# A change to a kernel

A Trainium2 kernel in raw Bass. Each change is traced through the code before it is run; then its result is given, and at the end why.

## The inputs

From the reference program:

~~~python
kernel_name = 'mk_gnn_preln_d2_gnn_r8_4a36c8'
~~~

The reference program's inputs, by name, type and shape:

~~~text
x: float32 [6250, 128]
src: int32 [100000]
dst: int32 [100000]
edge_type_16: int32 [100000]
L0_gnn_basis1: float32 [8, 128, 128]
L0_gnn_w_comp1: float32 [16, 8]
L0_gnn_loop_w1: float32 [128, 128]
L0_gnn_bias1: float32 [128]
L0_gnn_basis2: float32 [8, 128, 128]
L0_gnn_w_comp2: float32 [16, 8]
L0_gnn_loop_w2: float32 [128, 128]
L0_gnn_bias2: float32 [128]
L1_gnn_W1: float32 [128, 128]
L1_gnn_a1_src: float32 [4, 32]
L1_gnn_a1_dst: float32 [4, 32]
L1_gnn_b1: float32 [128]
L1_gnn_g1: float32 [128]
L1_gnn_beta1: float32 [128]
L1_gnn_W2: float32 [128, 128]
L1_gnn_a2_src: float32 [4, 32]
L1_gnn_a2_dst: float32 [4, 32]
L1_gnn_b2: float32 [128]
L1_gnn_g2: float32 [128]
L1_gnn_beta2: float32 [128]
~~~

## The kernel

This version passes the check below. Parts that the changes do not touch are left out, as marked.

~~~python
import concourse.bass as bass
from concourse import mybir
from contextlib import ExitStack
N = 6250
E = 100000
D = 128
NR = 16
NBAS = 8
P = 128
NW = 49
NPAD = NW * P
LASTROWS = N - (NW - 1) * P
RF = 112
TPR = 7
RL = TPR * P
NT = RF * TPR
NS = 832
CH = 32
NC = NS // CH
CW = 136
GR = 96
SR = 64
TG = 64
NSG = 16
BIG = 1.0e30
EPS = 1e-5
class Tok:
    def __init__(self, eng, fn, after):
        self.eng, self.fn, self.after = eng, fn, after
        self.sem = None
        self.load = False
        self.value = None
        self.needed = False
class Queue:
    def __init__(self):
        self.ops = {k: [] for k in "vatgs"}
        self.dma_count = {}
        self.chained = "vag"
    def do(self, eng, fn, *after, alone=False):
        t = Tok(eng, fn, [a for a in after if a is not None])
        if eng in self.chained and not alone:
            t.after += [x for x in self.ops[eng][-1:] if x.sem is None and not x.load]
        self.ops[eng].append(t)
        for a in t.after:
            a.needed = True
        return t
    def dma(self, eng, fn, sem, *after):
        t = self.do(eng, fn, *after, alone=True)
        t.sem = sem
        self.dma_count[sem] = self.dma_count.get(sem, 0) + 16
        t.value = self.dma_count[sem]
        return t
    def number(self):
        for ops in self.ops.values():
            n = 0
            for t in ops:
                if t.sem is None and t.needed:
                    n += 1
                    t.value = n
    def emit(self, eng, e, sems, dsems):
        seen = {}
        for t in self.ops[eng]:
# ... lines 63 to 68 left out
            ins = t.fn(e)
            if t.sem is not None:
                ins.then_inc(dsems[t.sem], 16)
            elif t.needed:
                ins.then_inc(sems[eng], 1)
def build(nc, I, out, dbg=None):
    f32 = mybir.dt.float32
    i32 = mybir.dt.int32
    ALU = mybir.AluOpType
    ACT = mybir.ActivationFunctionType
    q = Queue()
    ctx = ExitStack()
    with ctx:
        def sb(name, shape, dt=f32):
            return ctx.enter_context(nc.sbuf_tensor(name, shape, dt))
        Tt = [nc.dram_tensor(f"Ttab{l}", [NR * NPAD, D], f32).ap() for l in range(2)]
        T2 = [nc.dram_tensor(f"Gtab{l}", [NPAD, 132], f32).ap() for l in range(2)]
        X1D = nc.dram_tensor("X1D", [NPAD, D], f32).ap()
        AC = sb("AC", [P, 50 * CW])
        XW = sb("XW", [P, 50 * CW])
        Gr = sb("Gr", [P, GR * CW])
        Sr = sb("Sr", [P, SR * P])
        SRC = sb("SRC", [P, NS], i32)
        GID = sb("GID", [P, NS], i32)
        DL = sb("DL", [P, NS])
        DST = sb("DST", [P, NS])
        IL = sb("IL", [P, NS])
        OFF = sb("OFF", [1, NS], i32)
        OFT = sb("OFT", [1, NS], i32)
        OF3 = sb("OF3", [1, NS], i32)
        flag = sb("flag", [1, 1], i32)
        CONT = sb("CONT", [1, NS + 1])
        PFR = sb("PFR", [1, NS])
        PBR = sb("PBR", [1, NS])
        ident = sb("ident", [P, P])
        iota = sb("iota", [P, P])
        ones = sb("ones", [P, P])
        negs = sb("negs", [1, 4])
        hn = sb("hn", [P, 2, P])
        hT = sb("hT", [P, 2, P])
        lw = [sb(f"lw{l}", [P, P]) for l in range(2)]
        rb = [sb(f"rb{l}", [P, P]) for l in range(2)]
# ... lines 111 to 123 left out
        rstd = sb("rstd", [P, NW])
        nb = sb("nb", [P, NW])
# ... lines 126 to 132 left out
        LL = sb("LL", [1, 132])
        FF = sb("FF", [1, 132])
        PF = sb("PF", [1, 132])
        PB = sb("PB", [1, 132])
        ST = sb("ST", [1, 132])
        SB = sb("SB", [1, 132])
        CC = sb("CC", [1, 2, P])
        r2 = sb("r2", [1, 2, 4])
        l2 = sb("l2", [1, 2, 4])
        fa = sb("fa", [1, 4])
        sm = sb("sm", [P, 16])
        B = [ctx.enter_context(nc.psum_tensor(f"B{i}", [P, 512], f32)) for i in range(8)]
        esem = {k: ctx.enter_context(nc.semaphore(f"done_{k}")) for k in "vatgs"}
        dsem = {}
        def dma_sem(name):
            dsem[name] = ctx.enter_context(nc.semaphore(name))
            return name
        sg = [dma_sem(f"gather{i}") for i in range(NSG)]
        c_ones = q.do("g", lambda e: e.memset(ones[:, :], 1.0))
        c_id0 = q.do("g", lambda e: e.memset(ident[:, :], 0.0))
        c_ident = q.do("g", lambda e: e.affine_select(
            out=ident[:, :], in_=ident[:, :], compare_op=ALU.not_equal, fill=1.0, base=0,
            pattern=[[-1, P]], channel_multiplier=1), c_id0)
        c_iota = q.do("g", lambda e: e.iota(iota[:, :], pattern=[[1, P]], base=0, channel_multiplier=0,
                                            allow_small_or_imprecise_dtypes=True))
# ... lines 158 to 162 left out
        acw = AC[:, :].rearrange("p (w c) -> p w c", c=CW)
        xww = XW[:, :].rearrange("p (w c) -> p w c", c=CW)
        FL = RL
# ... lines 166 to 175 left out
        dF, sF, gF, lF, tF = flat[4:9]
# ... lines 177 to 193 left out
        REST = E - (RF - 1) * RL
# ... lines 195 to 202 left out
        m_x = q.do("v", lambda e: e.memset(acw[:, NW - 1, 0:D], 0.0))
# ... lines 204 to 206 left out
        par = {}
        def load(eng, name, dst, src):
            par[name] = q.dma(eng, lambda e: e.dma_start(dst, src), dma_sem(f"p_{name}"))
        def row(ap):
            return ap.partition_broadcast(P)
        def col(ap):
            return ap.rearrange("(p a) -> p a", a=1)
        bas = [XW[:, 4096 + l * 1024:4096 + (l + 1) * 1024] for l in range(2)]
# ... lines 215 to 227 left out
        Wd = [nc.dram_tensor(f"Wrel{l}", [NR, P, P], f32).ap() for l in range(2)]
# ... lines 229 to 264 left out
        t_wall = [None, None]
        def layer_stats(src, *after):
            ts = [q.do("v", lambda e, w=w: e.bn_stats(st6[:, w, :], src(w)), *after, alone=True) for w in range(NW)]
            for w in range(NW):
                t = q.do("v", lambda e, w=w: e.bn_aggr(mv[:, w, :], st6[:, w, :]), ts[w], alone=True)
            t = q.do("v", lambda e: e.tensor_scalar(out=rstd[:, :], in0=mv[:, :, 1], scalar1=EPS, scalar2=None, op0=ALU.add), t)
            t = q.do("a", lambda e: e.sqrt(rstd[:, :], rstd[:, :]), t)
            t = q.do("v", lambda e: e.reciprocal(rstd[:, :], rstd[:, :]), t)
            return q.do("v", lambda e: e.scalar_tensor_tensor(out=nb[:, :], in0=mv[:, :, 0], scalar=-1.0, in1=rstd[:, :], op0=ALU.mult, op1=ALU.mult), t)
        mix()
        t_stats = layer_stats(lambda w: acw[:, w, 0:D], ld_x)
# ... lines 276 to 281 left out
        def flat3(x):
            return x.rearrange("p (b e) -> p b e", b=TPR)
# ... lines 284 to 296 left out
        s_const, s_ready, s_row, s_rank, s_sc, s_back = (
            ctx.enter_context(nc.semaphore(f"sort_{n}")) for n in ("const", "ready", "row", "rank", "scatter", "back"))
        SRT = [nc.dram_tensor(f"sorted{k}", [RF * RL + 1, 1], i32).ap() for k in range(3)]
# ... lines 300 to 336 left out
        def rows(e):
            flagged = e.alloc_register("unsorted")
            e.reg_load(flagged, flag[0:1, 0:1])
            with e.If_ne(flagged, 0):
                with e.Fori(0, RF - 1) as r:
                    e.wait_ge(s_ready, 1)
                    e.sem_clear(s_ready)
                    e.dma_start(f_db.bitcast(i32), i_dst[bass.ds(r * RL, RL)].partition_broadcast(RF)).then_inc(s_row, 16)
                e.wait_ge(s_ready, 1)
                e.sem_clear(s_ready)
                e.dma_start(f_db[:, 0:REST].bitcast(i32), i_dst[(RF - 1) * RL:E].partition_broadcast(RF)).then_inc(s_row, 16)
            return e.nop()
        def reorder(e):
            flagged = e.alloc_register("unsorted")
            e.reg_load(flagged, flag[0:1, 0:1])
            with e.If_ne(flagged, 0):
# ... lines 353 to 361 left out
                with e.Fori(0, RL) as j:
# ... lines 363 to 365 left out
                    for k in range(3):
                        e.indirect_dma_start(out=SRT[k][0:RF * RL, :], out_offset=bass.IndirectOffsetOnAxis(ap=f_one[:, 0:1], axis=0),
                                             in_=f_one[:, 1 + k:2 + k], in_offset=None).then_inc(s_sc, 16)
                    e.drain()
                e.dma_start(SRT[1][RF * RL:RF * RL + 1, :], fdi[RF - 1:RF, RL - 1:RL]).then_inc(s_sc, 16)
                e.wait_ge(s_sc, 16 * (3 * RL + 1))
                for t, k, o in ((fsi, 0, 0), (fdi, 1, 0), (fri, 2, 0), (fni, 1, 1)):
                    e.dma_start(t, SRT[k][o:o + RF * RL, :].rearrange("(p j) a -> p (j a)", j=RL)).then_inc(s_back, 16)
                e.wait_ge(s_back, 64)
            return e.nop()
        q.do("s", rows, t_flag)
        t_rank = q.do("v", rank, t_flag)
        t_sorted = q.do("g", reorder, t_flag, t_flag)
        HS = NS // 2
        hsl = [slice(0, HS), slice(HS, NS)]
        tabs = {}
        def split(k, src_i, src_f):
            ti, th, tl = spi, spb[2 * k], spb[2 * k + 1]
            a = q.do("v", lambda e: e.tensor_scalar(out=ti, in0=src_i, scalar1=7, scalar2=7, op0=ALU.arith_shift_right, op1=ALU.arith_shift_left), t_sorted)
            b = q.do("v", lambda e: e.tensor_copy(th, ti), a)
            return q.do("v", lambda e: e.tensor_tensor(tl, src_f, th, ALU.subtract), b)
        def tables():
            t_dF = q.do("v", lambda e: e.tensor_copy(dF, fdi), t_sorted)
            t_sF = q.do("v", lambda e: e.tensor_copy(sF, fsi))
            t_gF = q.do("v", lambda e: e.tensor_copy(gF, fri))
            t_tF = q.do("v", lambda e: e.tensor_copy(tF, fni))
            t_lF = q.do("v", lambda e: e.tensor_tensor(lF, dF, tF, ALU.not_equal), t_tF)
            wfi = small[:, 0:14].bitcast(i32)
            wff = small[:, 14:28]
            cin, cs, ce, wb = small[:, 28:35], small[:, 35:42], small[:, 42:49], small[:, 49:56]
# ... lines 396 to 406 left out
            lastsel = q.do("g", lambda e: e.affine_select(
                out=small[:, 62:63], in_=ones[0:RF, 0:1], compare_op=ALU.not_equal, fill=BIG, base=-(RF - 1),
                pattern=[[0, 1]], channel_multiplier=1), t_cs)
            t_ce = q.do("v", lambda e: e.tensor_tensor(ce[:, 6:7], ce[:, 6:7], small[:, 62:63], ALU.max), t_cs, lastsel)
            yield
            pm = []
            for b in range(TPR):
                t1 = q.do("v", lambda e, b=b: e.tensor_scalar(
                    out=selt, in0=iosS[0:RF, :], scalar1=cs[:, b:b + 1], scalar2=None, op0=ALU.is_ge), t_ce, c_ios)
                pm.append(q.do("v", lambda e, b=b: e.scalar_tensor_tensor(
                    out=Pm[:, b, :], in0=iosS[0:RF, :], scalar=ce[:, b:b + 1], in1=selt, op0=ALU.is_lt, op1=ALU.mult), t1))
                yield
            yield
            sp = [split(0, fdi, dF), split(1, fsi, sF)]
            lb = spb[4]
            c1 = q.do("v", lambda e: e.tensor_copy(lb, lF), t_lF)
            t_gF = q.do("v", lambda e: e.scalar_tensor_tensor(out=gF, in0=gF, scalar=float(NPAD), in1=sF, op0=ALU.mult, op1=ALU.add))
            gid3 = GID[:, 0:NT].rearrange("p (t b) -> p b t", b=TPR)
            for b0, b1 in ((0, 4), (4, TPR)):
                for b in range(b0, b1):
                    mm = q.do("t", lambda e, b=b, b0=b0: e.transpose(B[7][:, (b - b0) * RF:(b - b0 + 1) * RF], flat3(gF)[:, b, :], ident[0:RF, 0:RF]),
                              t_gF, tabs.get("b7"), c_ident, t_rs)
                tabs["GID"] = tabs["b7"] = q.do("a", lambda e, b0=b0, b1=b1: e.copy(
                    gid3[:, b0:b1, :], B[7][:, 0:(b1 - b0) * RF].rearrange("p (b t) -> p b t", b=b1 - b0)), mm)
            s1 = q.do("v", lambda e: e.tensor_scalar(out=sli, in0=sli, scalar1=TG - 1, scalar2=None, op0=ALU.bitwise_and), c_sli)
            t_slb = q.do("v", lambda e: e.tensor_copy(slb[:, 0:TPR], sli), s1)
            w1 = q.do("v", lambda e: e.tensor_scalar(out=wbi, in0=wb, scalar1=1024.0, scalar2=None, op0=ALU.add), t_wb)
            w2 = q.do("v", lambda e: e.tensor_scalar(out=wbi, in0=wbi, scalar1=7, scalar2=7, op0=ALU.arith_shift_right, op1=ALU.arith_shift_left), w1)
            w3 = q.do("v", lambda e: e.tensor_copy(wb2[:, 0:7], wbi), w2)
            w4 = q.do("v", lambda e: e.tensor_scalar(out=wbf, in0=wb, scalar1=1024.0, scalar2=None, op0=ALU.add), w3)
            w5 = q.do("v", lambda e: e.tensor_tensor(wb2[:, 7:14], wbf, wb2[:, 0:7], ALU.subtract), w4)
            yield
            def select(parts, evac, *after):
                ev = None
                for h in range(2):
                    mm = None
                    for n, lhs in enumerate(parts):
                        for b in range(TPR):
                            mm = q.do("t", lambda e, b=b, h=h, lhs=lhs, n=n: e.matmul(
                                B[7][:, 0:HS], lhs(b), Pm[:, b, h * HS:(h + 1) * HS],
                                start=(n == 0 and b == 0), stop=(n == len(parts) - 1 and b == TPR - 1)),
                                tabs.get("b7"), pm[b], *after)
                    ev = tabs["b7"] = evac(h, mm)
                return ev
            def f3(x):
                return lambda b: flat3(x)[:, b, :]
            def wpart(k):
                return lambda b: wb2[:, k + b:k + b + 1].to_broadcast([RF, P])
            tabs["DST"] = select([f3(spb[0]), f3(spb[1])], lambda h, mm: q.do(
                "a", lambda e: e.copy(DST[:, hsl[h]], B[7][:, 0:HS]), mm), sp[0])
            yield
            def w_evac(h, mm):
                t = q.do("v", lambda e: e.scalar_tensor_tensor(out=DL[:, hsl[h]], in0=B[7][:, 0:HS], scalar=-1024.0,
                                                               in1=iosS[:, hsl[h]], op0=ALU.add, op1=ALU.add), mm, c_ios)
                t2 = q.do("v", lambda e: e.tensor_scalar(out=PFR[0:1, hsl[h]], in0=DL[0:1, hsl[h]], scalar1=float(NW),
                                                         scalar2=float(CW), op0=ALU.min, op1=ALU.mult), t)
                q.do("v", lambda e: e.tensor_copy(OFF[0:1, hsl[h]], PFR[0:1, hsl[h]]), t2)
                t3 = q.do("v", lambda e: e.tensor_scalar(out=OF3[0:1, hsl[h]], in0=DL[0:1, hsl[h]], scalar1=float(NW),
                                                         scalar2=12.0, op0=ALU.min, op1=ALU.mult), t)
                q.do("v", lambda e: e.scalar_tensor_tensor(out=DL[:, hsl[h]], in0=DL[:, hsl[h]], scalar=-float(P),
                                                           in1=DST[:, hsl[h]], op0=ALU.mult, op1=ALU.add), t3, tabs["DST"])
                return t
            tabs["OFF"] = select([wpart(0), wpart(7)], w_evac, w5)
            tabs["DL"] = q.ops["v"][-1]
            yield
            tabs["OFT"] = select([lambda b: slb[:, b:b + 1].to_broadcast([RF, P])], lambda h, mm: q.do(
                "a", lambda e: e.mul(OFT[0:1, hsl[h]], B[7][0:1, 0:HS], float(P)), mm), t_slb)
            yield "early"
            tabs["SRC"] = select([f3(spb[2]), f3(spb[3])], lambda h, mm: q.do(
                "a", lambda e: e.copy(SRC[:, hsl[h]], B[7][:, 0:HS]), mm), sp[1])
            yield
            tabs["IL"] = select([f3(lb)], lambda h, mm: q.do("a", lambda e: e.copy(IL[:, hsl[h]], B[7][:, 0:HS]), mm), c1)
            yield
            kl = PBR
            t_kl = None
            for h in range(2):
                mm = q.do("t", lambda e, h=h: e.matmul(B[7][0:1, 0:HS], ident[:, P - 1:P], DST[:, hsl[h]], start=True, stop=True),
                          tabs["b7"], tabs["DST"], c_ident)
                t_kl = tabs["b7"] = q.do("a", lambda e, h=h: e.copy(kl[0:1, hsl[h]], B[7][0:1, 0:HS]), mm)
            yield
            t1 = q.do("v", lambda e: e.memset(CONT[:, :], -BIG))
            t2 = q.do("v", lambda e: e.tensor_tensor(PFR[:, :], kl[:, :], DST[0:1, :], ALU.not_equal), t_kl, tabs["DST"])
            t3 = q.do("v", lambda e: e.tensor_tensor(CONT[:, 1:NS], kl[:, 0:NS - 1], DST[0:1, 1:NS], ALU.not_equal), t1)
            t3 = q.do("v", lambda e: e.tensor_scalar(out=CONT[:, 1:NS], in0=CONT[:, 1:NS], scalar1=-BIG, scalar2=None, op0=ALU.mult), t3)
            t4 = q.do("v", lambda e: e.scalar_tensor_tensor(out=PBR[:, :], in0=PFR[:, :], scalar=-BIG, in1=CONT[:, 1:NS + 1], op0=ALU.mult, op1=ALU.add), t3, t2)
            tabs["rows"] = q.do("v", lambda e: e.scalar_tensor_tensor(out=PFR[:, :], in0=PFR[:, :], scalar=-BIG, in1=CONT[:, 0:NS], op0=ALU.mult, op1=ALU.add), t4)
            for l in range(2):
                for k, n in enumerate(("as", "ad")):
                    a0 = q.do("v", lambda e, l=l, k=k: e.tensor_scalar(out=ab[:, l, 4 * k:4 * k + 4], in0=hm[:, :], scalar1=acol[:, l, k:k + 1],
                                                                       scalar2=None, op0=ALU.mult), par[n + str(l + 1)], c_hm)
                a1 = q.do("t", lambda e, l=l: e.transpose(B[7][:, 0:P], wx[l][:, 0:P], ident[:, :]), par[f"wx{l + 1}"], c_ident, tabs["b7"])
                a2 = q.do("a", lambda e, l=l: e.copy(wt[:, l, :], B[7][:, 0:P]), a1)
                a3 = q.do("t", lambda e, l=l: e.matmul(B[7][:, 0:8], wt[:, l, :], ab[:, l, :], start=True, stop=True), a2, a0)
                tabs["b7"] = q.do("a", lambda e, l=l: e.copy(wx[l][:, P:CW], B[7][:, 0:8]), a3)
# ... lines 501 to 504 left out
        hn_read = [None, None]
        hT_read = [None, None]
        bT_read = [None, None]
        def transposed(w, t_h):
            j = w % 2
            a = q.do("t", lambda e: e.transpose(B[5 + j][:, 0:P], hn[:, j, :], ident[:, :]), t_h, bT_read[j], c_ident)
            hn_read[j] = a
            bT_read[j] = q.do("v", lambda e: e.tensor_copy(hT[:, j, :], B[5 + j][:, 0:P]), a, hT_read[j], alone=True)
            return bT_read[j]
        gtok = []
        def tile(t, tab, *after):
            n = len(gtok)
            gtok.append(q.dma("g", lambda e: e.indirect_dma_start(
                out=Gr[:, t % TG * P:(t % TG + 1) * P], out_offset=None, in_=tab[:, :],
                in_offset=bass.IndirectOffsetOnAxis(ap=GID[:, t:t + 1], axis=0)),
                sg[n % NSG], gtok[n - NSG] if n >= NSG else None, *after))
        def gather(s, tab, idx, width, *after):
            n = len(gtok)
            gtok.append(q.dma("g", lambda e: e.indirect_dma_start(
                out=Gr[:, (s % GR) * CW:(s % GR) * CW + width], out_offset=None, in_=tab[:, :],
                in_offset=bass.IndirectOffsetOnAxis(ap=idx[:, s:s + 1], axis=0)),
                sg[n % NSG], gtok[n - NSG] if n >= NSG else None, *after))
        vregs = {}
        pregs = {}
        def load_offs(eng, regs, key, tab, s0, n, *after):
            def fn(e):
                if key not in regs:
                    regs[key] = [e.alloc_register(f"{eng}{key}_{j}") for j in range(n)]
                return e.reg_load(regs[key], tab[0:1, s0:s0 + n])
            t = q.do(eng, fn, *after, alone=True)
            t.load = True
            return t
        def off(e, regs, key, j, top):
            return e.snap(regs[key][j], min_val=0, max_val=top)
        def sel(s):
            return Sr[:, (s % SR) * P:(s % SR + 1) * P]
        s_tb = [dma_sem(f"tb{j}") for j in range(3)]
        TB = [Sr[:, j * 2048:(j + 1) * 2048] for j in range(3)]
        last_acc = None
        s_x2 = dma_sem("x2")
        maketab = tables()
        early = False
        before = []
        for L in range(2):
            n = str(L + 1)
            bfree = [None] * 5
            tb_written = [None] * 3
            n5 = 0
            ready = {}
            for w in range(-1, NW):
                if w + 1 < NW:
                    w1, j = w + 1, (w + 1) % 2
                    if L == 0:
                        th = q.do("a", lambda e, w1=w1, j=j: e.activation(
                            hn[:, j, :], acw[:, w1, 0:D], ACT.Relu, bias=nb[:, w1:w1 + 1], scale=rstd[:, w1:w1 + 1]),
                            t_stats, hn_read[j], alone=True)
                    else:
                        th = q.do("a", lambda e, w1=w1, j=j: e.activation(hn[:, j, :], acw[:, w1, 0:D], ACT.Relu), last_acc, hn_read[j], alone=True)
                    ready[w1] = transposed(w1, th)
                if w < 0:
                    continue
                j = w % 2
                evs = []
                for k in range(5):
                    bk = n5 % 5
                    n5 += 1
                    if k < 4:
                        mm = q.do("t", lambda e, k=k, j=j, bk=bk, L=L: e.matmul(
                            B[bk][:, :], hT[:, j, :], XW[:, L * 2048 + k * 512:L * 2048 + (k + 1) * 512], start=True, stop=True),
                            ready[w], bfree[bk], t_wall[L], *(before if w == 0 else []))
                        tbw = TB[w % 3][:, k * 512:(k + 1) * 512]
                        if k % 2 == 0:
                            ev = q.do("a", lambda e, tbw=tbw, bk=bk: e.copy(tbw, B[bk][:, :]), mm, tb_written[w % 3], alone=True)
                        else:
                            ev = q.do("v", lambda e, tbw=tbw, bk=bk: e.tensor_copy(tbw, B[bk][:, :]), mm, tb_written[w % 3], alone=True)
                        evs.append(ev)
                    else:
                        hT_read[j] = mm = q.do("t", lambda e, j=j, L=L, bk=bk: e.matmul(B[bk][:, 0:P], hT[:, j, :], lw[L][:, :], start=True, stop=True),
                                               ready[w], bfree[bk], par["lw" + n], par["rb" + n])
                        ev = q.do("v", lambda e, w=w, L=L, bk=bk: e.tensor_tensor(acw[:, w, 0:D], B[bk][:, 0:P], rb[L][:, :], ALU.add), mm, alone=True)
                    bfree[bk] = ev
                t_init = ev
                tb_written[w % 3] = q.dma("s", lambda e, w=w, L=L: e.dma_start(
                    Tt[L].rearrange("(r n) o -> n r o", r=NR)[w * P:(w + 1) * P, :, :],
                    TB[w % 3].rearrange("p (r o) -> p r o", r=NR)), s_tb[w % 3], *evs)
                if L == 0 and w >= 1 and not early:
                    early = next(maketab) == "early"
            if L == 0:
                while not early:
                    early = next(maketab) == "early"
                more = maketab
                t_tables = [tabs["GID"], tabs["DL"], tabs["OFF"], tabs["OFT"]]
            else:
                X0 = XW[:, 0:NW * P].rearrange("p (w f) -> p w f", f=P)
                m_x = q.do("v", lambda e: e.memset(X0[:, NW - 1, :], 0.0), hT_read[0], hT_read[1])
                q.dma("s", lambda e: e.dma_start(
                    X0[:, 0:NW - 1, :], I["x"][0:(NW - 1) * P, :].rearrange("(w p) f -> p w f", p=P)), s_x2, hT_read[0], hT_read[1])
                ld_x2 = q.dma("s", lambda e: e.dma_start(X0[0:LASTROWS, NW - 1, :], I["x"][(NW - 1) * P:N, :]), s_x2, m_x)
                more = iter(())
                t_tables = []
            mains = {}
            accs = {}
            built = {}
            LOOK, LAG = 8, 2
            for s in range(-LOOK, NS + LAG):
                sn = s + LOOK
                if sn < NT:
                    tile(sn, Tt[L], mains.get(sn - TG + NS - NT), *(tb_written + before + t_tables if sn == 0 else []))
                if sn < NS:
                    built[sn] = q.do("v", lambda e, sn=sn: e.tensor_scalar(
                        out=sel(sn), in0=iota[:, :], scalar1=DL[:, sn:sn + 1], scalar2=None, op0=ALU.is_equal),
                        mains.get(sn - SR), *(tb_written + t_tables + [c_iota, last_acc, t_init] if sn == 0 else []), alone=True)
                if 0 <= s < NS:
                    bk = s % 4
                    if s % 16 == 0:
                        load_offs("t", pregs, s % 32 // 16, OFT, s, 16, tabs["OFT"])
                    def main(e, s=s, bk=bk):
                        o = off(e, pregs, s % 32 // 16, s % 16, (TG - 1) * P)
                        return e.matmul(B[bk][:, 0:P], sel(s), Gr[:, bass.ds(o, P)], start=True, stop=True)
                    mains[s] = q.do("t", main, built[s], gtok[L * NT + min(s, NT - 1)], accs.get(s - 4), *([x for x in bfree if x] if s < 4 else []))
                sa = s - LAG
                if sa >= 0:
                    if sa % 16 == 0:
                        load_offs("v", vregs, sa % 32 // 16, OFF, sa, 16, tabs["OFF"])
                    def add(e, s=sa, bk=sa % 4):
                        a = AC[:, bass.ds(off(e, vregs, s % 32 // 16, s % 16, NW * CW), P)]
                        return e.tensor_tensor(a, a, B[bk][:, 0:P], ALU.add)
                    accs[sa] = q.do("v", add, mains[sa], accs.get(sa - 1), t_init if sa == 0 else None, alone=True)
                    if sa % 16 == 8:
                        next(more, None)
            for _ in more:
                pass
            last_acc = accs[NS - 1]
            before = [last_acc]
        X1 = Gr[:, 0:NW * P].rearrange("p (w f) -> p w f", f=P)
        t_x1 = []
        for k in range(7):
            t_x1.append(q.do("v", lambda e, k=k: e.scalar_tensor_tensor(
                out=X1[:, 7 * k:7 * k + 7, :], in0=acw[:, 7 * k:7 * k + 7, 0:D], scalar=0.0, in1=X0[:, 7 * k:7 * k + 7, :],
                op0=ALU.max, op1=ALU.add), ld_x2, last_acc, m_x, alone=True))
        s_x1 = dma_sem("x1")
        st_x1 = q.dma("s", lambda e: e.dma_start(X1D.rearrange("(w p) f -> p w f", p=P), X1), s_x1, t_x1[-1])
        t_stats = layer_stats(lambda w: X1[:, w, :], t_x1[-1])
        s_t2 = dma_sem("t2")
        s_x3 = dma_sem("x3")
# ... lines 650 to 652 left out
        OT = Gr[:, 0:NPAD]
        TM = Sr[:, 0:NW * P]
# ... lines 655 to 660 left out
        CK = [(4 * k, min(4 * k + 4, NW)) for k in range(13)]
        final = []
        t_hT = {}
        for L in range(2):
# ... lines 665 to 667 left out
            xws = {}
            def project(w, lhsT, *after, L=L, bfree=bfree, t2w=t2w, xws=xws):
                bk = w % 3
                mm = q.do("t", lambda e: e.matmul(B[bk][:, 0:CW], lhsT, wx[L][:, :], start=True, stop=True),
# ... lines 672 to 712 left out
            def G3(c, a, b):
                o = (c * CH) % GR
                return Gr[:, o * CW:(o + CH) * CW].rearrange("p (s c) -> p s c", c=CW)[:, :, a:b]
            def prep(c, L=L, st=st, mains=mains, start=start, m_r=m_r, t_a3=t_a3):
                c0 = c * CH
                for s in range(c0, c0 + CH):
# ... lines 719 to 724 left out
                            st["built"][s] = q.do("v", lambda e, s=s: e.tensor_scalar(
                                out=sel(s), in0=iota[:, :], scalar1=DL[:, s:s + 1], scalar2=None, op0=ALU.is_equal),
                                mains.get(s - SR), *(start if s == 0 else []), alone=s > 0)
# ... lines 728 to 748 left out
                            def fn(e, g=g, j=j):
                                m = 4 * g + j
                                return e.matmul(B[5][:, 12 * m:12 * m + 12], sts[:, g % 2, j * P:(j + 1) * P],
                                                A3[:, bass.ds(off(e, pregs, g // 4, 4 * (g % 4) + j, 12 * NW), 12)], start=True, stop=True)
# ... lines 753 to 799 left out
                st["R"] = q.do("v", lambda e: e.tensor_copy(llv[:, :, 0], stv[:, :, 32]), tb, t6)
# ... lines 801 to 827 left out
            def weigh(c, k, st=st):
                def fn(e):
                    g = G3(c, 0, 128)[:, 8 * k:8 * k + 8, :].rearrange("p s (h f) -> p s h f", h=4)
                    w = G3(c, 128, 132)[:, 8 * k:8 * k + 8, :].unsqueeze(3).to_broadcast([P, 8, 4, 32])
                    return e.tensor_tensor(g, g, w, ALU.mult)
                st["y"][(c, k)] = q.do("v", fn, st["ee"][c], *gtok[t0 + c * CH + 8 * k:t0 + c * CH + 8 * k + 8], alone=True)
            def add(s, st=st, accs=accs, mains=mains, m_ac=m_ac):
                if s % 16 == 0:
                    load_offs("v", vregs, s % 32 // 16, OFF, s, 16)
                after = accs.get(s - 1)
                if s % CH == 0:
                    def scale(e, k):
                        o = off(e, vregs, 0, 0, NW * CW)
                        if k == 0:
                            a = AC[:, bass.ds(o, P)].rearrange("p (h f) -> p h f", h=4)
                            return e.tensor_tensor(a, a, scs[:, :].unsqueeze(2).to_broadcast([P, 4, 32]), ALU.mult)
                        a = AC[:, bass.ds(o + P, 4)]
                        return e.tensor_tensor(a, a, scs[:, :], ALU.mult)
                    q.do("v", lambda e: scale(e, 0), st["sc"][s // CH], after, m_ac, alone=True)
                    after = st["scr"] = q.do("v", lambda e: scale(e, 1), alone=True)
                def fn(e, bk=s % 3):
                    a = AC[:, bass.ds(off(e, vregs, s % 32 // 16, s % 16, NW * CW), CW)]
                    return e.tensor_tensor(a, a, B[bk][:, 0:CW], ALU.add)
                accs[s] = q.do("v", fn, mains[s], after, alone=True)
            for _ in prep(0):
                pass
            LAG = 2
# ... lines 855 to 878 left out
            F = lambda k: fin[:, k, :].rearrange("p (a w h) -> p a w h", a=2, h=4)
# ... lines 880 to 893 left out
            O = acw[:, 0:NW, 0:D]
            X4 = xww[:, 0:NW, 0:D].rearrange("p w (h f) -> p w h f", h=4)
            def four(x, a, b):
                return x[:, a:b].unsqueeze(3).to_broadcast([P, b - a, 4, 32])
# ... lines 898 to 917 left out
            if L == 1:
                XS = Sr[:, 0:NW * P].rearrange("p (w f) -> p w f", f=P)
# ... lines 920 to 948 left out
        def _(e):
            q.emit("v", e, esem, dsem)
        @block.scalar
        def _(e):
            q.emit("a", e, esem, dsem)
        @block.tensor
        def _(e):
            q.emit("t", e, esem, dsem)
        @block.gpsimd
        def _(e):
            q.emit("g", e, esem, dsem)
        @block.sync
        def _(e):
            q.emit("s", e, esem, dsem)
_INS = ['x', 'src', 'dst', 'edge_type_16', 'L0_gnn_basis1', 'L0_gnn_w_comp1', 'L0_gnn_loop_w1', 'L0_gnn_bias1',
# ... lines 964 to 966 left out
def kernel(**inputs):
# ... lines 968 to 972 left out
    for name in _INS:
        a = np.ascontiguousarray(inputs[name])
        arrays[f"in_{name}"] = a
        args[name] = nc.dram_tensor(f"in_{name}", a.shape, mybir.dt.from_np(a.dtype), kind="ExternalInput").ap()
    out = nc.dram_tensor("out", (N, D), mybir.dt.float32, kind="ExternalOutput").ap()
# ... lines 978 to 981 left out
~~~

## The check

Each version is built for the chip and then run in the instruction-level simulator with its race detector on. The run must end, and the outputs must be finite and agree with the reference within bounds. A version can fail by a data race, a semaphore race, a deadlock, NaN or inf, wrong values, a read of memory that it has not written, or a refusal by the build. The simulator fills memory that was never written with NaN and refuses most reads of bytes that still belong to an earlier tile.

## Change 1, to the kernel above

~~~diff
--- before.py
+++ after.py
@@ -21,6 +21,13 @@
 GR = 96
 SR = 64
 TG = 64
+SRR = 16
+NROW = NPAD + P
+FIRST = 96
+EVERY = 9
+NK = (NS - 1 - FIRST) // EVERY + 1
+TAIL = 2
+NKP = 96
 NSG = 16
 BIG = 1.0e30
 EPS = 1e-5
@@ -81,10 +88,10 @@
     with ctx:
         def sb(name, shape, dt=f32):
             return ctx.enter_context(nc.sbuf_tensor(name, shape, dt))
-        Tt = [nc.dram_tensor(f"Ttab{l}", [NR * NPAD, D], f32).ap() for l in range(2)]
+        Tt = [nc.dram_tensor(f"Ttab{l}", [NR * NROW, D], f32).ap() for l in range(2)]
         T2 = [nc.dram_tensor(f"Gtab{l}", [NPAD, 132], f32).ap() for l in range(2)]
         X1D = nc.dram_tensor("X1D", [NPAD, D], f32).ap()
-        AC = sb("AC", [P, 50 * CW])
+        AC = sb("AC", [P, 51 * CW])
         XW = sb("XW", [P, 50 * CW])
         Gr = sb("Gr", [P, GR * CW])
         Sr = sb("Sr", [P, SR * P])
@@ -136,6 +143,7 @@
         PB = sb("PB", [1, 132])
         ST = sb("ST", [1, 132])
         SB = sb("SB", [1, 132])
+        left = sb("left", [1, 1], i32)
         CC = sb("CC", [1, 2, P])
         r2 = sb("r2", [1, 2, 4])
         l2 = sb("l2", [1, 2, 4])
@@ -377,6 +385,9 @@
         t_rank = q.do("v", rank, t_flag)
         t_sorted = q.do("g", reorder, t_flag, t_flag)
         HS = NS // 2
+        AV, CNT, PWK = SB[0:1, 0:NKP], ST[0:1, 0:NKP + 1], LL[0:1, 0:NKP]
+        ORD, OWR, ODR = (x[0:1, 0:NKP].bitcast(i32) for x in (FF, PF, PB))
+        RSTA, RSTD = (CC[0:1, k, 0:NW].bitcast(i32) for k in range(2))
         hsl = [slice(0, HS), slice(HS, NS)]
         tabs = {}
         def split(k, src_i, src_f):
@@ -420,7 +431,7 @@
             sp = [split(0, fdi, dF), split(1, fsi, sF)]
             lb = spb[4]
             c1 = q.do("v", lambda e: e.tensor_copy(lb, lF), t_lF)
-            t_gF = q.do("v", lambda e: e.scalar_tensor_tensor(out=gF, in0=gF, scalar=float(NPAD), in1=sF, op0=ALU.mult, op1=ALU.add))
+            t_gF = q.do("v", lambda e: e.scalar_tensor_tensor(out=gF, in0=gF, scalar=float(NROW), in1=sF, op0=ALU.mult, op1=ALU.add))
             gid3 = GID[:, 0:NT].rearrange("p (t b) -> p b t", b=TPR)
             for b0, b1 in ((0, 4), (4, TPR)):
                 for b in range(b0, b1):
@@ -461,6 +472,7 @@
                 t2 = q.do("v", lambda e: e.tensor_scalar(out=PFR[0:1, hsl[h]], in0=DL[0:1, hsl[h]], scalar1=float(NW),
                                                          scalar2=float(CW), op0=ALU.min, op1=ALU.mult), t)
                 q.do("v", lambda e: e.tensor_copy(OFF[0:1, hsl[h]], PFR[0:1, hsl[h]]), t2)
+                tabs["W"] = q.do("v", lambda e: e.tensor_scalar(out=PBR[0:1, hsl[h]], in0=DL[0:1, hsl[h]], scalar1=float(NW), scalar2=None, op0=ALU.min), t)
                 t3 = q.do("v", lambda e: e.tensor_scalar(out=OF3[0:1, hsl[h]], in0=DL[0:1, hsl[h]], scalar1=float(NW),
                                                          scalar2=12.0, op0=ALU.min, op1=ALU.mult), t)
                 q.do("v", lambda e: e.scalar_tensor_tensor(out=DL[:, hsl[h]], in0=DL[:, hsl[h]], scalar=-float(P),
@@ -471,6 +483,20 @@
             yield
             tabs["OFT"] = select([lambda b: slb[:, b:b + 1].to_broadcast([RF, P])], lambda h, mm: q.do(
                 "a", lambda e: e.mul(OFT[0:1, hsl[h]], B[7][0:1, 0:HS], float(P)), mm), t_slb)
+            t = q.do("v", lambda e: e.memset(AV, float(NW)), tabs["W"])
+            t = q.do("v", lambda e: e.tensor_copy(AV[:, 0:NK], PBR[0:1, FIRST:NS:EVERY]), t)
+            t = q.do("v", lambda e: e.memset(CNT[:, 0:1], 0.0), t)
+            t = q.do("v", lambda e: e.tensor_tensor_scan(CNT[:, 1:NKP + 1], ones[0:1, 0:NKP], AV, 0.0, ALU.add, ALU.min), t)
+            t = q.do("v", lambda e: e.tensor_tensor(AV, CNT[:, 1:NKP + 1], CNT[:, 0:NKP], ALU.is_gt), t)
+            t = q.do("v", lambda e: e.scalar_tensor_tensor(out=PWK, in0=CNT[:, 0:NKP], scalar=-float(NW + 1), in1=AV, op0=ALU.add, op1=ALU.mult), t)
+            t = q.do("v", lambda e: e.tensor_scalar(out=PWK, in0=PWK, scalar1=float(NW + 1), scalar2=None, op0=ALU.add), t)
+            t = q.do("v", lambda e: e.tensor_scalar(out=ORD, in0=PWK, scalar1=float(CW), scalar2=None, op0=ALU.mult), t)
+            t = q.do("v", lambda e: e.tensor_scalar(out=OWR, in0=PWK, scalar1=float(NW), scalar2=float(CW), op0=ALU.min, op1=ALU.mult), t)
+            t = q.do("v", lambda e: e.tensor_scalar(out=ODR, in0=PWK, scalar1=float(NW), scalar2=float(P), op0=ALU.min, op1=ALU.mult), t)
+            t = q.do("v", lambda e: e.tensor_scalar(out=left[:, :], in0=CNT[:, NK + TAIL:NK + TAIL + 1], scalar1=-1.0, scalar2=float(NW), op0=ALU.mult, op1=ALU.add), t)
+            t = q.do("v", lambda e: e.tensor_scalar(out=PWK[:, 0:NW], in0=iota[0:1, 0:NW], scalar1=CNT[:, NK + TAIL:NK + TAIL + 1], scalar2=float(NW), op0=ALU.add, op1=ALU.min), t, c_iota)
+            t = q.do("v", lambda e: e.tensor_scalar(out=RSTA, in0=PWK[:, 0:NW], scalar1=float(CW), scalar2=None, op0=ALU.mult), t)
+            tabs["slots"] = q.do("v", lambda e: e.tensor_scalar(out=RSTD, in0=PWK[:, 0:NW], scalar1=float(P), scalar2=None, op0=ALU.mult), t)
             yield "early"
             tabs["SRC"] = select([f3(spb[2]), f3(spb[3])], lambda h, mm: q.do(
                 "a", lambda e: e.copy(SRC[:, hsl[h]], B[7][:, 0:HS]), mm), sp[1])
@@ -482,7 +508,7 @@
             for h in range(2):
                 mm = q.do("t", lambda e, h=h: e.matmul(B[7][0:1, 0:HS], ident[:, P - 1:P], DST[:, hsl[h]], start=True, stop=True),
                           tabs["b7"], tabs["DST"], c_ident)
-                t_kl = tabs["b7"] = q.do("a", lambda e, h=h: e.copy(kl[0:1, hsl[h]], B[7][0:1, 0:HS]), mm)
+                t_kl = tabs["b7"] = q.do("a", lambda e, h=h: e.copy(kl[0:1, hsl[h]], B[7][0:1, 0:HS]), mm, tabs["slots"])
             yield
             t1 = q.do("v", lambda e: e.memset(CONT[:, :], -BIG))
             t2 = q.do("v", lambda e: e.tensor_tensor(PFR[:, :], kl[:, :], DST[0:1, :], ALU.not_equal), t_kl, tabs["DST"])
@@ -539,103 +565,197 @@
         def sel(s):
             return Sr[:, (s % SR) * P:(s % SR + 1) * P]
         s_tb = [dma_sem(f"tb{j}") for j in range(3)]
-        TB = [Sr[:, j * 2048:(j + 1) * 2048] for j in range(3)]
-        last_acc = None
+        TB = [Sr[:, (j + 1) * 2048:(j + 2) * 2048] for j in range(3)]
+        def selr(s):
+            return Sr[:, s % SRR * P:(s % SRR + 1) * P]
+        aregs, wregs, sregs = {}, {}, {}
+        s_fv, s_ft, s_fd, s_fs = (ctx.enter_context(nc.semaphore(f"rest_{n}")) for n in ("vector", "tensor", "stored", "dma"))
         s_x2 = dma_sem("x2")
         maketab = tables()
         early = False
-        before = []
+        bfree = [None] * 5
+        tb_written = [None] * 3
+        n5 = 0
+        ready = {}
+        wl = [XW[:, l * 2048:(l + 1) * 2048] for l in range(2)]
+        def rows_of(l, w0):
+            return Tt[l].rearrange("(r n) o -> n r o", r=NR)[w0, :, :]
+        m_ac = q.do("g", lambda e: e.memset(AC[:, NW * CW:51 * CW], 0.0))
+        for w in range(-1, NW):
+            if w + 1 < NW:
+                w1, j = w + 1, (w + 1) % 2
+                th = q.do("a", lambda e, w1=w1, j=j: e.activation(
+                    hn[:, j, :], acw[:, w1, 0:D], ACT.Relu, bias=nb[:, w1:w1 + 1], scale=rstd[:, w1:w1 + 1]),
+                    t_stats, hn_read[j], alone=True)
+                ready[w1] = transposed(w1, th)
+            if w < 0:
+                continue
+            j = w % 2
+            evs = []
+            for k in range(5):
+                bk = n5 % 5
+                n5 += 1
+                if k < 4:
+                    mm = q.do("t", lambda e, k=k, j=j, bk=bk: e.matmul(
+                        B[bk][:, :], hT[:, j, :], wl[0][:, k * 512:(k + 1) * 512], start=True, stop=True),
+                        ready[w], bfree[bk], t_wall[0])
+                    tbw = TB[w % 3][:, k * 512:(k + 1) * 512]
+                    if k % 2 == 0:
+                        ev = q.do("a", lambda e, tbw=tbw, bk=bk: e.copy(tbw, B[bk][:, :]), mm, tb_written[w % 3], alone=True)
+                    else:
+                        ev = q.do("v", lambda e, tbw=tbw, bk=bk: e.tensor_copy(tbw, B[bk][:, :]), mm, tb_written[w % 3], alone=True)
+                    evs.append(ev)
+                else:
+                    hT_read[j] = mm = q.do("t", lambda e, j=j, bk=bk: e.matmul(B[bk][:, 0:P], hT[:, j, :], lw[0][:, :], start=True, stop=True),
+                                           ready[w], bfree[bk], par["lw1"], par["rb1"])
+                    ev = q.do("v", lambda e, w=w, bk=bk: e.tensor_tensor(acw[:, w, 0:D], B[bk][:, 0:P], rb[0][:, :], ALU.add), mm, alone=True)
+                bfree[bk] = ev
+            t_init = ev
+            tb_written[w % 3] = q.dma("s", lambda e, w=w: e.dma_start(
+                rows_of(0, slice(w * P, (w + 1) * P)), TB[w % 3].rearrange("p (r o) -> p r o", r=NR)), s_tb[w % 3], *evs)
+            if w == 0:
+                for l in range(2):
+                    tb_written[0] = q.dma("s", lambda e, l=l: e.dma_start(
+                        rows_of(l, slice(NPAD, NROW)), TB[0].rearrange("p (r o) -> p r o", r=NR)), s_tb[0], *evs)
+            if w >= 1 and not early:
+                early = next(maketab) == "early"
+        while not early:
+            early = next(maketab) == "early"
+        before = tb_written + [tabs["GID"], tabs["DL"], tabs["OFF"], tabs["OFT"], t_init, c_iota, m_ac]
+        def onward(k, *after):
+            global_n = k * 5
+            if k % 8 == 0:
+                load_offs("a", aregs, "turn", ORD, k, 8, tabs["slots"])
+                load_offs("v", wregs, "turn", OWR, k, 8, tabs["slots"])
+                load_offs("s", sregs, "turn", ODR, k, 8, tabs["slots"])
+            j, tb = k % 2, TB[k % 3]
+            th = q.do("a", lambda e: e.activation(hn[:, j, :], AC[:, bass.ds(off(e, aregs, "turn", k % 8, 50 * CW), P)], ACT.Relu),
+                      *after, hn_read[j], alone=True)
+            yield
+            rd = transposed(k, th)
+            yield
+            evs = []
+            for i in range(5):
+                bk = 3 + (global_n + i) % 2
+                if i < 4:
+                    mm = q.do("t", lambda e, i=i, bk=bk: e.matmul(
+                        B[bk][:, :], hT[:, j, :], wl[1][:, i * 512:(i + 1) * 512], start=True, stop=True), rd, bfree[bk], t_wall[1])
+                    tbw = tb[:, i * 512:(i + 1) * 512]
+                    ev = q.do("a", lambda e, tbw=tbw, bk=bk: e.copy(tbw, B[bk][:, :]), mm, tb_written[k % 3], alone=True)
+                    evs.append(ev)
+                else:
+                    hT_read[j] = mm = q.do("t", lambda e, bk=bk: e.matmul(B[bk][:, 0:P], hT[:, j, :], lw[1][:, :], start=True, stop=True),
+                                           rd, bfree[bk], par["lw2"], par["rb2"])
+                    ev = chain[0] = q.do("v", lambda e, bk=bk: e.tensor_tensor(
+                        AC[:, bass.ds(off(e, wregs, "turn", k % 8, NW * CW), P)], B[bk][:, 0:P], rb[1][:, :], ALU.add), mm, chain[0], alone=True)
+                bfree[bk] = ev
+                yield
+            tb_written[k % 3] = q.dma("s", lambda e: e.dma_start(
+                rows_of(1, bass.ds(off(e, sregs, "turn", k % 8, NPAD), P)), tb.rearrange("p (r o) -> p r o", r=NR)), s_tb[k % 3], tb_written[(k - 1) % 3], *evs)
+        def rest(e, body):
+            flagged = e.alloc_register("windows_left")
+            e.reg_load(flagged, left[0:1, 0:1])
+            with e.If_ne(flagged, 0):
+                ra, rd = e.alloc_register("rest_window"), e.alloc_register("rest_rows")
+                with e.Fori(0, NW) as i:
+                    body(e, i, ra, rd)
+            return e.nop()
+        def rest_vector(e, i, ra, rd):
+            def turn():
+                e.wait_ge(s_ft, 1)
+                e.sem_clear(s_ft)
+            e.reg_load(ra, RSTA[0:1, bass.ds(i, 1)])
+            win = AC[:, bass.ds(e.snap(ra, min_val=0, max_val=NW * CW), P)]
+            e.tensor_scalar(out=hn[:, 0, :], in0=win, scalar1=0.0, scalar2=None, op0=ALU.max).then_inc(s_fv, 1)
+            turn()
+            e.tensor_copy(hT[:, 0, :], B[5][:, 0:P]).then_inc(s_fv, 1)
+            for k in range(4):
+                turn()
+                e.tensor_copy(TB[0][:, k * 512:(k + 1) * 512], B[3][:, :]).then_inc(s_fv, 1)
+            turn()
+            e.tensor_tensor(win, B[3][:, 0:P], rb[1][:, :], ALU.add)
+            e.drain()
+            e.sem_inc(s_fd, 1)
+            e.wait_ge(s_fs, 16)
+            e.sem_clear(s_fs)
+        def rest_tensor(e, i, ra, rd):
+            def turn():
+                e.wait_ge(s_fv, 1)
+                e.sem_clear(s_fv)
+            turn()
+            e.transpose(B[5][:, 0:P], hn[:, 0, :], ident[:, :]).then_inc(s_ft, 1)
+            for k in range(4):
+                turn()
+                e.matmul(B[3][:, :], hT[:, 0, :], wl[1][:, k * 512:(k + 1) * 512], start=True, stop=True).then_inc(s_ft, 1)
+            turn()
+            e.matmul(B[3][:, 0:P], hT[:, 0, :], lw[1][:, :], start=True, stop=True).then_inc(s_ft, 1)
+        def rest_store(e, i, ra, rd):
+            e.reg_load(rd, RSTD[0:1, bass.ds(i, 1)])
+            e.wait_ge(s_fd, 1)
+            e.sem_clear(s_fd)
+            e.dma_start(rows_of(1, bass.ds(e.snap(rd, min_val=0, max_val=NPAD), P)),
+                        TB[0].rearrange("p (r o) -> p r o", r=NR)).then_inc(s_fs, 16)
+        chain = [t_init]
+        last_acc = None
+        LOOK, LAG = 8, 2
         for L in range(2):
-            n = str(L + 1)
-            bfree = [None] * 5
-            tb_written = [None] * 3
-            n5 = 0
-            ready = {}
-            for w in range(-1, NW):
-                if w + 1 < NW:
-                    w1, j = w + 1, (w + 1) % 2
-                    if L == 0:
-                        th = q.do("a", lambda e, w1=w1, j=j: e.activation(
-                            hn[:, j, :], acw[:, w1, 0:D], ACT.Relu, bias=nb[:, w1:w1 + 1], scale=rstd[:, w1:w1 + 1]),
-                            t_stats, hn_read[j], alone=True)
-                    else:
-                        th = q.do("a", lambda e, w1=w1, j=j: e.activation(hn[:, j, :], acw[:, w1, 0:D], ACT.Relu), last_acc, hn_read[j], alone=True)
-                    ready[w1] = transposed(w1, th)
-                if w < 0:
-                    continue
-                j = w % 2
-                evs = []
-                for k in range(5):
-                    bk = n5 % 5
-                    n5 += 1
-                    if k < 4:
-                        mm = q.do("t", lambda e, k=k, j=j, bk=bk, L=L: e.matmul(
-                            B[bk][:, :], hT[:, j, :], XW[:, L * 2048 + k * 512:L * 2048 + (k + 1) * 512], start=True, stop=True),
-                            ready[w], bfree[bk], t_wall[L], *(before if w == 0 else []))
-                        tbw = TB[w % 3][:, k * 512:(k + 1) * 512]
-                        if k % 2 == 0:
-                            ev = q.do("a", lambda e, tbw=tbw, bk=bk: e.copy(tbw, B[bk][:, :]), mm, tb_written[w % 3], alone=True)
-                        else:
-                            ev = q.do("v", lambda e, tbw=tbw, bk=bk: e.tensor_copy(tbw, B[bk][:, :]), mm, tb_written[w % 3], alone=True)
-                        evs.append(ev)
-                    else:
-                        hT_read[j] = mm = q.do("t", lambda e, j=j, L=L, bk=bk: e.matmul(B[bk][:, 0:P], hT[:, j, :], lw[L][:, :], start=True, stop=True),
-                                               ready[w], bfree[bk], par["lw" + n], par["rb" + n])
-                        ev = q.do("v", lambda e, w=w, L=L, bk=bk: e.tensor_tensor(acw[:, w, 0:D], B[bk][:, 0:P], rb[L][:, :], ALU.add), mm, alone=True)
-                    bfree[bk] = ev
-                t_init = ev
-                tb_written[w % 3] = q.dma("s", lambda e, w=w, L=L: e.dma_start(
-                    Tt[L].rearrange("(r n) o -> n r o", r=NR)[w * P:(w + 1) * P, :, :],
-                    TB[w % 3].rearrange("p (r o) -> p r o", r=NR)), s_tb[w % 3], *evs)
-                if L == 0 and w >= 1 and not early:
-                    early = next(maketab) == "early"
-            if L == 0:
-                while not early:
-                    early = next(maketab) == "early"
-                more = maketab
-                t_tables = [tabs["GID"], tabs["DL"], tabs["OFF"], tabs["OFT"]]
-            else:
+            if L == 1:
                 X0 = XW[:, 0:NW * P].rearrange("p (w f) -> p w f", f=P)
-                m_x = q.do("v", lambda e: e.memset(X0[:, NW - 1, :], 0.0), hT_read[0], hT_read[1])
+                m_x = q.do("v", lambda e: e.memset(X0[:, NW - 1, :], 0.0), hT_read[0], hT_read[1], t_rest)
                 q.dma("s", lambda e: e.dma_start(
-                    X0[:, 0:NW - 1, :], I["x"][0:(NW - 1) * P, :].rearrange("(w p) f -> p w f", p=P)), s_x2, hT_read[0], hT_read[1])
+                    X0[:, 0:NW - 1, :], I["x"][0:(NW - 1) * P, :].rearrange("(w p) f -> p w f", p=P)), s_x2, hT_read[0], hT_read[1], t_rest)
                 ld_x2 = q.dma("s", lambda e: e.dma_start(X0[0:LASTROWS, NW - 1, :], I["x"][(NW - 1) * P:N, :]), s_x2, m_x)
-                more = iter(())
-                t_tables = []
             mains = {}
             accs = {}
             built = {}
-            LOOK, LAG = 8, 2
+            turn = iter(())
             for s in range(-LOOK, NS + LAG):
                 sn = s + LOOK
                 if sn < NT:
-                    tile(sn, Tt[L], mains.get(sn - TG + NS - NT), *(tb_written + before + t_tables if sn == 0 else []))
+                    tile(sn, Tt[L], mains.get(sn - TG + NS - NT), *(before if sn == 0 else []))
                 if sn < NS:
                     built[sn] = q.do("v", lambda e, sn=sn: e.tensor_scalar(
-                        out=sel(sn), in0=iota[:, :], scalar1=DL[:, sn:sn + 1], scalar2=None, op0=ALU.is_equal),
-                        mains.get(sn - SR), *(tb_written + t_tables + [c_iota, last_acc, t_init] if sn == 0 else []), alone=True)
+                        out=selr(sn), in0=iota[:, :], scalar1=DL[:, sn:sn + 1], scalar2=None, op0=ALU.is_equal),
+                        mains.get(sn - SRR), *(before if sn == 0 else []), alone=True)
                 if 0 <= s < NS:
-                    bk = s % 4
+                    bk = s % 3
                     if s % 16 == 0:
                         load_offs("t", pregs, s % 32 // 16, OFT, s, 16, tabs["OFT"])
                     def main(e, s=s, bk=bk):
                         o = off(e, pregs, s % 32 // 16, s % 16, (TG - 1) * P)
-                        return e.matmul(B[bk][:, 0:P], sel(s), Gr[:, bass.ds(o, P)], start=True, stop=True)
-                    mains[s] = q.do("t", main, built[s], gtok[L * NT + min(s, NT - 1)], accs.get(s - 4), *([x for x in bfree if x] if s < 4 else []))
+                        return e.matmul(B[bk][:, 0:P], selr(s), Gr[:, bass.ds(o, P)], start=True, stop=True)
+                    mains[s] = q.do("t", main, built[s], gtok[L * NT + min(s, NT - 1)], accs.get(s - 3), *([x for x in bfree if x] if s < 3 else []))
                 sa = s - LAG
                 if sa >= 0:
                     if sa % 16 == 0:
                         load_offs("v", vregs, sa % 32 // 16, OFF, sa, 16, tabs["OFF"])
-                    def add(e, s=sa, bk=sa % 4):
+                    def add(e, s=sa, bk=sa % 3):
                         a = AC[:, bass.ds(off(e, vregs, s % 32 // 16, s % 16, NW * CW), P)]
                         return e.tensor_tensor(a, a, B[bk][:, 0:P], ALU.add)
-                    accs[sa] = q.do("v", add, mains[sa], accs.get(sa - 1), t_init if sa == 0 else None, alone=True)
-                    if sa % 16 == 8:
-                        next(more, None)
-            for _ in more:
-                pass
+                    accs[sa] = chain[0] = q.do("v", add, mains[sa], chain[0], alone=True)
+                    if L == 0:
+                        if sa % 16 == 8:
+                            next(maketab, None)
+                        k = (sa + 1 - FIRST) // EVERY
+                        if sa + 1 >= FIRST and (sa + 1 - FIRST) % EVERY == 0 and k < NK:
+                            for _ in turn:
+                                pass
+                            turn = onward(k, accs[sa])
+                        next(turn, None)
             last_acc = accs[NS - 1]
-            before = [last_acc]
+            if L == 0:
+                for _ in turn:
+                    pass
+                for _ in maketab:
+                    pass
+                for k in range(NK, NK + TAIL):
+                    for _ in onward(k, chain[0]):
+                        pass
+                after = [chain[0], tabs["slots"]] + bfree[3:5] + bT_read + hT_read + tb_written
+                q.do("s", lambda e: rest(e, rest_store), tabs["slots"])
+                q.do("t", lambda e: rest(e, rest_tensor), tabs["slots"])
+                t_rest = q.do("v", lambda e: rest(e, rest_vector), *after)
+                before = tb_written + [t_rest]
         X1 = Gr[:, 0:NW * P].rearrange("p (w f) -> p w f", f=P)
         t_x1 = []
         for k in range(7):
~~~

### Trace

1. The diff, hunk by hunk.
 - Constants: `SRR=16`, `NROW=6400`, `FIRST=96`, `EVERY=9`, `NK=82`, `TAIL=2`, `NKP=96`.
 - `Tt` gets `NR * NROW` rows; `AC` gets window 50; `left` is added.
 - `AV, CNT, PWK, ORD, OWR, ODR, RSTA, RSTD` are views of `SB, ST, LL, FF, PF, PB, CC`.
 - `gF` is scaled by `NROW`.
 - `w_evac` also writes the window numbers to `PBR`; a chain of vector operations builds the schedule; the copy into `kl` waits on `tabs["slots"]`.
 - `TB` moves to `Sr[2048:8192]`; `selr` rings over `Sr[0:2048]`.
 - Layer 0 projection stands alone. `onward` projects layer 1 windows inside the layer 0 scatter loop, on banks 3, 4, 5, 6; the scatter uses banks 0 to 2. `rest` handles leftover windows under a runtime If, with four new semaphores.

2. Sizes. The strided slice `PBR[0:1, FIRST:NS:EVERY]` takes 96, 105, ..., 825: 82 elements, equal to `NK` and to `AV[:, 0:NK]`. `CNT` needs 97 of 132 columns. `load_offs(..., k, 8, ...)` at k=80 reads columns 80 to 87 of 96. The `AC` growth is 544 bytes per partition and `left` is one word; the total cannot be formed from the printed allocations.

3. Is the schedule right? The scan gives CNT[k+1] = min(CNT[k]+1, AV[k]), from zero. A turn handles window CNT[k] only if CNT[k+1] > CNT[k], so CNT[k] < AV[k], the window of slot 96+9k. `onward(k, accs[sa])` begins when sa+1 = 96+9k, so adds 0 to 95+9k are done. Slots are in window order, so every slot of window CNT[k] has been added. Otherwise PWK = (NW+1)·1 = 50: ORD gives 50·136 = 6800, and 6800+128 fits in 51·136 = 6936. OWR and ODR clamp to 49: the dummy window of `AC` and rows 6272 to 6399 of `NROW`. At 832/49, about 17 slots per window against 9 per turn, CNT keeps up. By k=81 it is at most 48; the entries of `AV` past 82 are 49, so k=82 and 83 take the last windows. `left` is 49 − CNT[84], 0 for evenly spread edges.

4. Who writes the schedule before it is read? `tabs["W"]` is queued on vector between t and the DL rewrite; that rewrite waits t3, and unflagged vector operations also wait on the operation before them. After the first, which names `tabs["W"]`, each new operation of the schedule names its predecessor `t`. `PWK` is reused for the rest list only after ORD, OWR and ODR have read it. ACT, vector and sync register loads name `tabs["slots"]`. The overwrite of `PBR` as `kl` now waits on it as well. fp32 values written to int32 views are whole and at most 6800. These are SBUF operands at legal alignment.

5. Is window 50 ever read unwritten? `m_ac` zeroes `AC[:, NW*CW:51*CW]` on GpSimd. It is in `before`, which `built[0]` waits for; `mains[0]` waits `built[0]`, the first add waits `mains[0]`, and the first `onward` activation waits an add. The chain closes. Whether an omitted line also sets window 49 is not printed.

6. Turn k=0, starting at sa=95. First next: register loads and the activation. Second: the transpose into B[5] and the copy to hT. Third to seventh: five matmuls on banks 3,4,3,4,3. Eighth: the store. Nine iterations are available, so the turn ends before k=1. The last, k=81, starts at sa=824 and has 8 nexts, which suffice; a drain loop follows anyway. For k=1, `global_n`=5, so banks start at 4; each matmul waits `bfree[bk]`. hn, hT and the transpose banks wait `hn_read`, `hT_read` and `bT_read`.

7. Could the accumulator window be written while ACT reads it? The new value is written by the fifth matmul's vector add. That matmul needs hT, which needs the activation. Adds of later slots touch windows above CNT[k]. Dummy writes and padding adds share window 49, but both extend `chain[0]`, so each waits on the one before. No unordered pair.

8. PSUM collisions, which the Trainium skill says raise an error for two engines on one bank and quadrant: scatter uses banks 0 to 2, with `mains[s]` waiting `accs.get(s - 3)`; the first three also wait every entry of `bfree`. The tables keep bank 7. Disjoint.

9. Do the stores order? At w=0 three transfers go on `s_tb[0]` with totals 16, 32, 48; only the token of 48 survives in `tb_written[0]`, so no wait can pass on a partial count. In `onward` the store waits `tb_written[(k - 1) % 3]`, so dummy-row writes to rows 6272 onward never overlap. The padding write of table 1 ended before the w=3 evacuations. TB reuse waits `tb_written[k % 3]`.

10. `Sr`: rings occupy 0:2048, buffers 2048:8192, exactly `SR*P`. `built[sn]` waits `mains.get(sn - 16)`, issued 16 slots earlier; with LOOK 8 that is mains[s−8], already queued. Whether an omitted early scratch lies in 6144:8192 is not printed.

11. Deadlock? Tensor order at sa=95: mains[97], then mains[98], then the transpose. mains[98] waits accs[95], queued on vector before. The transpose waits the activation, which waits the same add. Vector's copy to hT waits the transpose, queued before. No cycle.

12. `rest`: sync, tensor and vector each test `left`. With 0 all three fall through. `t_rest` sits on a nop; the Trainium skill says a nop is no completion signal for work in flight. Here the nop itself waits on `chain[0]`, both banks, hT readers and `tb_written`, so nothing it stands for is in flight. If taken, every handshake alternates 1 and clear, a drain precedes `sem_inc`, and the last step waits the store at 16.

13. Layer 1. `tile(0)` and `built[0]` wait `tb_written + [t_rest]`. X0 overwrites XW, holding `wl[1]`, only after `hT_read` and `t_rest`. `onward` names `t_wall[1]` when queued; `mix()` is called earlier but its body is partly omitted, so that token stays unverified. The borrowed LL, FF, PF, PB, ST, SB and CC are rewritten in the later phase by partly omitted code; their last readers precede `t_rest`, except rest lists, which end in it too.

14. Weighing. No printed line fails. The riskiest new access is the `onward` rewrite of an accumulator window during the layer 0 scatter; it closes through `AV`'s limit on CNT and `mm, chain[0]`. Residual doubt lies in scratch aliasing in unprinted lines, value setup by `mix`, and builder acceptance of the dynamic loops. The forecast is a pass.

Verdict before the run: it passes the check (chance of passing: 73 in 100).

### Result

The version passed the check.

## Why change 1 passed

A near version failed with a data race:

~~~text
RaceCondition: Single-core race (core 0)
WRITE(Ttab1) without proper synchronization with prior op WRITE(Ttab1) that updates tb0 to 288, but this WRITE only waited on tb0 >= 272. Both are SDMA packets (numbered per (queue, engine) ring, over the whole run, in the order their producers registered them): prior is packets on HWDGE queue of SP (qSPDynamicHW) engines 0,1,2,3,4,5,6,7,8,9,10,11,12,13,14,15 (#77 on engine 0); current is packets on HWDGE queue of SP (qSPDynamicHW) engines 0,1,2,3,4,5,6,7,8,9,10,11,12,13,14,15 (#78 on engine 0): same ring (engine 0), but no packet from #77 up to (not including) #78 carries DMB or WB, and a bit [cut]
[cut]
~~~

From that version to this one:

~~~diff
--- before.py
+++ after.py
@@ -614,4 +614,8 @@
             tb_written[w % 3] = q.dma("s", lambda e, w=w: e.dma_start(
                 rows_of(0, slice(w * P, (w + 1) * P)), TB[w % 3].rearrange("p (r o) -> p r o", r=NR)), s_tb[w % 3], *evs)
+            if w == 0:
+                for l in range(2):
+                    tb_written[0] = q.dma("s", lambda e, l=l: e.dma_start(
+                        rows_of(l, slice(NPAD, NROW)), TB[0].rearrange("p (r o) -> p r o", r=NR)), s_tb[0], *evs)
             if w >= 1 and not early:
                 early = next(maketab) == "early"
@@ -648,5 +652,5 @@
                 yield
             tb_written[k % 3] = q.dma("s", lambda e: e.dma_start(
-                rows_of(1, bass.ds(off(e, sregs, "turn", k % 8, NPAD), P)), tb.rearrange("p (r o) -> p r o", r=NR)), s_tb[k % 3], *evs)
+                rows_of(1, bass.ds(off(e, sregs, "turn", k % 8, NPAD), P)), tb.rearrange("p (r o) -> p r o", r=NR)), s_tb[k % 3], tb_written[(k - 1) % 3], *evs)
         def rest(e, body):
             flagged = e.alloc_register("windows_left")
~~~

The easiest place to break was the set of `onward` stores into `Ttab1`. Their rows come from a register, `off(e, sregs, "turn", k % 8, NPAD)`, and every turn without a finished window writes the same rows from 6272. Buffers and semaphores rotate by `k % 3`, so waiting on `tb_written[k % 3]` alone leaves neighbouring turns unordered. `tb_written[(k - 1) % 3]` makes each store wait for the one before.

The near version lacked that wait. There `s_tb[0]` had 17 projection stores, w = 0, 3, ..., 48, so 272; the store raising it to 288 is turn k=0. The later store knew only 272; it is likely k=1, the next packet on engine 0. With evenly spread edges these turns would hold windows 0 and 1, which share no rows, so the edges here are likely not evenly spread and both were dummy turns; the message does not say. Dummy turns do share rows, even though no edge names them.

The rule comes from the message and the Trainium skill's DMA page: one queue does not order two DMAs' writes; a completion wait does. Here two padding stores raise the 17 to 19, so k=0 starts from 304 and its store makes 320. The padding store to `Ttab1` is ordered too, since k=0's evacuations wait on `tb_written[0]`. That padding also initialises rows which the gather's `tab[:, :]` covers, though no index in `GID` names them.

On a chip. No chip run of this version is shown, and a pass in the simulator leaves that open.

The trace in hindsight. Step 9 decided it: it quoted `tb_written[(k - 1) % 3]` and what it orders. Step 14 ranked the accumulator rewrite as riskiest; the near run failed at the stores instead.

Step 3: "so k=82 and 83 take the last windows" is false for the evenly spread edges it assumes. CNT will have caught up with `AV` long before, so with slot 825 in window 48 CNT[82] is 48: k=82 takes window 48 and k=83 is a dummy. `left` is still 0.

The pass settles, for these inputs in the simulator, the doubts about `mix` and scratch aliasing, which rested on left-out lines, and about builder acceptance of the dynamic loops. Whether the `rest` loop body executed is not shown.

To carry over. When DMA stores to one DRAM tensor take their rows from a register and rotate over several semaphores, check that each store waits for the previous store, not only for the last user of its own buffer.
